# A change to a kernel

A Trainium2 kernel in Tile. Each change is traced through the code before it is run; then its result is given, and at the end why.

## The inputs

From the reference program:

~~~python
kernel_name = 'mk_cond_resid_d1_seqx_r2_324d77'
_drawn_inputs = setup_inputs
def setup_inputs(seed: int=0):
    np.random.seed(seed)
    _w = jnp.asarray
    def _rec_inputs():
        import jax
        import jax.numpy as jnp
        _rk = jax.random.key(seed)
        x = 7.22e-05 + 1 * jax.random.normal(jax.random.fold_in(_rk, 1), (16, 512, 1024), jnp.float32)
        _lenS = 512 - jax.random.randint(jax.random.fold_in(_rk, 7), (16,), 0, max(1, 512 // 4) + 1, jnp.int32)
        _lenS2 = 512 - jax.random.randint(jax.random.fold_in(_rk, 8), (16,), 0, max(1, 512 // 4) + 1, jnp.int32)
        cond_2048 = jax.random.bernoulli(jax.random.fold_in(_rk, 11), 0.5063, (16, 1024)).astype(jnp.float32)
        return (x, cond_2048)
    x, cond_2048 = _rec_inputs()
    def _L0_cond_setup():
        import jax, jax.numpy as jnp
        import numpy as np
        NH = 8
        NEG = -1e+30
        key = jax.random.key(seed)
        k1, k2, k3, k4 = jax.random.split(key, 4)
        B, D, T = (4, 512, 1024)
        x = jax.random.normal(k1, (B, D, T), dtype=jnp.float32)
        mask = jax.random.randint(k2, (B, T), 0, 2).astype(jnp.float32)
        lim = float(np.sqrt(6.0 / (D + D)))
        Wq = jax.random.uniform(k3, (D, D), dtype=jnp.float32, minval=-lim, maxval=lim)
        Wo = jax.random.uniform(k4, (D, D), dtype=jnp.float32, minval=-lim, maxval=lim)
        return {'x': x, 'mask': mask, 'Wq': Wq, 'Wo': Wo}
    _L0_cond_all = _L0_cond_setup()
    _L0_cond_in = {k: v for k, v in _L0_cond_all.items() if k in ('Wq', 'Wo')}
    del _L0_cond_all
    return {'x': x, 'cond_2048': cond_2048, 'L0_cond_Wq': _L0_cond_in['Wq'], 'L0_cond_Wo': _L0_cond_in['Wo']}
def setup_inputs(seed=0):
    import zlib
    import numpy as np
    out = dict(_drawn_inputs(seed))
    spreads = {}
    factors = {}
    for name, (base, spread) in spreads.items():
        noise = np.random.default_rng([zlib.crc32(name.encode()), seed]).standard_normal(out[name].shape)
        drawn = base * np.exp(spread * noise) if base else spread * noise
        out[name] = jnp.asarray(drawn.astype(out[name].dtype))
    for name, factor in factors.items():
        out[name] = (out[name] * factor).astype(out[name].dtype)
    return out
~~~

## The kernel

This version passes the check below. Parts that the changes do not touch are left out, as marked.

~~~python
from contextlib import ExitStack, contextmanager
import numpy as np
import concourse.bacc as bacc
import concourse.bass as bass
import concourse.tile as tile
from concourse import mybir
from concourse.bass_utils import run_bass_kernel_spmd
from concourse.masks import make_identity
F32 = mybir.dt.float32
F32R = mybir.dt.float32r
F16 = mybir.dt.float16
I32 = mybir.dt.int32
AF = mybir.ActivationFunctionType
ALU = mybir.AluOpType
AX = mybir.AxisListType
PS = bass.MemoryType.PSUM
P = 128
D = 512
T = 1024
H = 8
DK = 64
NP = H // 2
DC = D // P
TB = T // P
SCALE = 0.125
NEG = -1.0e30
C = 544
# ... lines 28 to 30 left out
NB = TB + 1
# ... lines 32 to 38 left out
HPO = 300
FIRST = {544: 40, 528: 54, 512: 0}
class Fast:
    def __init__(self, ctx, tc, x, x_nat, mask_t, wq_t, wo_t, out):
        self.tc, self.nc = tc, tc.nc
        self.x, self.x_nat, self.out = x, x_nat, out
        self.B = B = x.shape[0] // T
        self.wide = [512 if b in (0, B - 2, B - 1) else C if b < 5 else 528 for b in range(B)]
        self.kept = [C if b < B - 2 else 512 for b in range(B)]
        pool = lambda name, bufs, **k: ctx.enter_context(tc.tile_pool(name=name, bufs=bufs, **k))
        self.const = pool("const", 1)
        self.one = pool("one", 1)
        self.dram = pool("dram", 8, space=bass.MemoryType.DRAM)
        self.ps_m = pool("ps_m", 2, space=PS)
        self.begun = ExitStack()
        self.ps_0 = self.begun.enter_context(tc.tile_pool(name="ps_0", bufs=2, space=PS))
        self.ps_w = self.begun.enter_context(tc.tile_pool(name="ps_w", bufs=1, space=PS))
        self.context_out, self.left, self.read, self.spots, self.spot_reads = None, [], [], False, []
        self.main = lambda: pool("ps_s", 1, space=PS).tile([P, 6, 512], F32, tag="s", name="pss")
        self.st = {}
        self.scatters = []
        self.exp, self.pool = [], []
        self.paced, self.beat = False, None
        self.urgent, self.spare = [], []
        self.soon = []
        self.w, self.raw = {}, {}
        self.src = {"q": wq_t, "o": wo_t}
        self.setup(mask_t)
    def sb(self, shape, dt, tag, bufs=1):
        return self.one.tile(shape, dt, tag=tag, bufs=bufs, name=tag)
    def pm(self, shape):
        return self.ps_m.tile(shape, F32, tag="m", name="pm")
    def setup(self, mask_t):
        nc, const = self.nc, self.const
        B = self.B
        fixed = self.fixed = lambda name, shape, dt=F32: const.tile(shape, dt, name=name)
        self.mt = fixed("mt", [P, B, TB])
        nc.sync.dma_start(out=self.mt, in_=mask_t)
        self.tri = fixed("tri", [P, P], F16)
        nc.vector.memset(self.tri, 1.0)
        nc.gpsimd.affine_select(out=self.tri, in_=self.tri, pattern=[[1, P]], compare_op=ALU.is_gt, fill=0.0,
                                base=0, channel_multiplier=-1)
        self.on16 = fixed("on16", [P, P], F16)
        nc.vector.memset(self.on16, 1.0)
        def iota(name, shape, pattern, base=0, mult=0, dt=F32):
            t = fixed(name, shape, dt)
            nc.gpsimd.iota(t, pattern=pattern, base=base, channel_multiplier=mult,
                           allow_small_or_imprecise_dtypes=True)
            return t
        self.tok = iota("tok", [P, TB], [[P, TB]], 0, 1)
        self.kk = iota("kk", [P, NB - 1], [[P, NB - 1]], P, 0)
        self.kk_kept = fixed("kk_kept", [P, NB - 1])
        for k, first in ((0, P), (4, C)):
            nc.gpsimd.iota(self.kk_kept[:, k:k + 4], pattern=[[P, 4]], base=first, channel_multiplier=0,
                           allow_small_or_imprecise_dtypes=True)
        self.ionb = iota("ionb", [P, NB], [[1, NB]], 0, 0)
        self.io128 = iota("io128", [P, P], [[1, P]], 0, 0, F16)
        self.ident = fixed("ident", [P, P])
# ... lines 97 to 99 left out
        self.n = fixed("n", [P, B])
        self.lo = fixed("lo", [P, B, TB], F16)
        self.oht = fixed("oht", [P, B, TB, NB], F16)
        self.hit = fixed("hit", [P, B, 5])
        self.npad = fixed("npad", [P, B])
        self.ok = fixed("ok", [P, B])
        self.cap = fixed("cap", [P, B])
        nc.gpsimd.memset(self.cap, float(C))
        for a in (528, 512):
            nc.gpsimd.memset(self.cap[:, self.wide.index(a, 1):], float(a))
        nc.gpsimd.memset(self.cap[:, 0:1], float(self.wide[0]))
# ... lines 111 to 116 stand in the diff
        self.number = iota("number", [P, B], [[1, B]], 0, 0)
        self.place = iota("place", [P, B], [[1, B]], -1, 0)
        nc.gpsimd.memset(self.place[:, 0:1], float(B - 1))
    def setup2(self):
        nc, fixed = self.nc, self.fixed
        self.quad = fixed("quad", [P, HG])
        nc.vector.tensor_reduce(self.quad, self.ident.rearrange("p (r t) -> p r t", r=HG), AX.X, ALU.add)
        self.xh = fixed("xh", [P, DC, CQ], F16)
        self.xl = fixed("xl", [P, DC, CQ], F16)
        for t in (self.xh, self.xl):
            nc.gpsimd.memset(t[:, :, self.wide[0]:self.wide[0] + 2], 0.0)
        self.rcol = [fixed("rcol%d" % k, [P, P]) for k in range(2)]
        self.smcol = [fixed("smcol%d" % k, [P, P]) for k in range(2)]
        for t in self.rcol + self.smcol:
            nc.gpsimd.memset(t, 0.0)
        self.two = fixed("two", [P, DK], F16)
        nc.vector.tensor_tensor(self.two, self.ident[:, :DK], self.ident[:, DK:], ALU.add)
        self.big = fixed("big", [P, self.B + 2 * DC])
        self.par = fixed("par", [P, 2])
        nc.vector.tensor_tensor(self.par, self.quad[:, 0:2], self.quad[:, 2:4], ALU.add)
        self.low = fixed("low", [P, 1])
        nc.vector.tensor_reduce(self.low, self.ident.rearrange("p (r k t) -> p k r t", r=HG, k=2)[:, 1], AX.XY, ALU.add)
        self.sign = fixed("sign", [P, 1])
        nc.vector.tensor_scalar(self.sign, self.low, -2.0, 1.0, ALU.mult, ALU.add)
    def load(self, name, c, half=None, after=None):
        if name not in self.w:
            self.w[name] = tuple(self.fixed("w" + name + k, [P, DC, D], F16) for k in "hl")
        cols = slice(0, D) if half is None else slice(half * D // 2, (half + 1) * D // 2)
        raw = self.sb([P, D], F32, *(("xa", 13) if name == "q" else ("xi", 8)))[:, cols]
        self.once(self.nc.sync.dma_start(out=raw, in_=self.src[name][c * P:(c + 1) * P, cols]), after)
        self.raw[name, c, half] = raw, cols
    def split(self, name, c, half=None):
        nc = self.nc
        raw, cols = self.raw[name, c, half]
        hi, lo = (w[:, c, cols] for w in self.w[name])
        nc.scalar.activation(hi, raw, AF.Copy, scale=SW)
        def rest():
            nc.vector.scalar_tensor_tensor(lo, raw, SW, hi, ALU.mult, ALU.subtract)
        return rest
    def order(self):
        nc, B = self.nc, self.B
        mh = self.given16
        nc.vector.tensor_scalar(mh, self.mt, 0.5, None, ALU.is_gt)
# ... lines 160 to 167 stand in the diff
    def placed(self, b0, b1):
        B, n = self.B, b1 - b0
        at = self.sb([P, n, B], F16, "c", 4)
        self.nc.vector.tensor_tensor(at, self.rank.unsqueeze(1).broadcast_to([P, n, B]),
                                     self.place[:, b0:b1].unsqueeze(2).broadcast_to([P, n, B]), ALU.is_equal)
        return at
    def permute(self, b0, b1):
        nc, B, n = self.nc, self.B, b1 - b0
        at, mh = self.placed(b0, b1), self.given16
        each = self.sb([P, n, TB, B], F16, "hl", 2)
        nc.vector.tensor_tensor(each, at.unsqueeze(2).broadcast_to([P, n, TB, B]),
                                mh.rearrange("p b j -> p j b").unsqueeze(1).broadcast_to([P, n, TB, B]), ALU.mult)
        with nc.allow_low_precision(reason="one of the terms is 0 or 1, the others are 0"):
            nc.vector.tensor_reduce(self.act16[:, b0:b1], each, AX.X, ALU.add)
    def sources(self, b0, b1):
        nc, B, n = self.nc, self.B, b1 - b0
        base = self.base[:, b0:b1]
        who = self.placed(b0, b1)
        nc.vector.tensor_tensor(who, who, self.number.unsqueeze(1).broadcast_to([P, n, B]), ALU.mult)
        nc.vector.tensor_reduce(base, who, AX.X, ALU.add)
        nc.vector.tensor_copy(self.first_row[:, b0:b1], base[0:1, :])
        nc.vector.tensor_scalar(base, base, float(T), None, ALU.mult)
    def active(self, b0, b1):
        mh = self.act16[:, b0:b1]
        self.act = mh, mh
    def slots(self, b0, b1):
        nc = self.nc
        B = b1 - b0
        NC = B * TB
        bs = slice(b0, b1)
        n = self.n[:, bs]
        mb, mh = self.act
        pr = self.pm([P, B, TB])
        nc.tensor.matmul(pr, lhsT=self.tri, rhs=mh, start=True, stop=False)
        for s in range(1, TB):
            nc.tensor.matmul(pr[:, :, s:], lhsT=self.on16, rhs=mh[:, :, :TB - s], start=False, stop=(s == TB - 1))
        pn = self.pm([P, B])
        for j in range(TB):
            self.pe = nc.tensor.matmul(pn, lhsT=self.on16, rhs=mh[:, :, j], start=(j == 0), stop=(j == TB - 1)).ins
        nc.vector.tensor_copy(n, pn)
        base = self.sb([P, B, TB], F32, "sc", 3)
        nc.vector.tensor_tensor(base, self.tok.unsqueeze(1).broadcast_to([P, B, TB]), pr, ALU.subtract)
        nc.vector.tensor_tensor(base, base, n.unsqueeze(2).broadcast_to([P, B, TB]), ALU.add)
        slot = self.sb([P, NC], F32, "sc", 3)
        s3 = slot.rearrange("p (b j) -> p b j", j=TB)
        nc.vector.tensor_tensor(s3, pr, base, ALU.subtract)
        nc.vector.tensor_tensor(s3, s3, mb, ALU.mult)
        nc.vector.tensor_tensor(s3, s3, base, ALU.add)
        far = self.sb([P, NC], F32, "tmp", 2)
        kept = self.kept[b0]
        nc.vector.tensor_scalar(far, slot, float(kept), float(5 * P - kept), ALU.is_ge, ALU.mult)
        nc.vector.tensor_tensor(slot, slot, far, ALU.add)
        ge = self.sb([P, NC, NB - 1], F16, "c", 4)
        nc.vector.tensor_tensor(ge, slot.unsqueeze(2).broadcast_to([P, NC, NB - 1]),
                                self.kk.unsqueeze(1).broadcast_to([P, NC, NB - 1]), ALU.is_ge)
        hi = self.sb([P, NC], F32, "tmp", 2)
        nc.vector.tensor_reduce(hi, ge, AX.X, ALU.add)
        nc.vector.scalar_tensor_tensor(self.lo[:, bs].rearrange("p b j -> p (b j)"), hi, -float(P), slot, ALU.mult, ALU.add)
        oh = self.sb([P, NC, NB], F16, "c", 4)
        nc.vector.tensor_tensor(oh, hi.unsqueeze(2).broadcast_to([P, NC, NB]),
                                self.ionb.unsqueeze(1).broadcast_to([P, NC, NB]), ALU.is_equal)
        for b in range(B):
            nc.vector.tensor_tensor(self.oht[:, b0 + b], oh[:, b * TB:(b + 1) * TB, :],
                                    self.tok.unsqueeze(2).broadcast_to([P, TB, NB]), ALU.mult)
    def slots_of(self, b):
# ... lines 233 to 240 stand in the diff
        nc.vector.tensor_tensor(put, self.tok, free, ALU.mult)
        pn = self.pm([P, 1])
        for j in range(TB):
            nc.tensor.matmul(pn, lhsT=self.on16, rhs=mb[:, j:j + 1], start=(j == 0), stop=(j == TB - 1))
        pr = self.pm([P, TB])
        nc.tensor.matmul(pr, lhsT=self.tri, rhs=mb, start=True, stop=False)
        for s in range(1, TB):
# ... lines 248 to 263 stand in the diff
    def facts_sums(self, b0, b1):
        nc = self.nc
        B = b1 - b0
        bs = slice(b0, b1)
        n, ok = self.n[:, bs], self.ok[:, bs]
        nc.vector.tensor_tensor(self.hit[:, bs], self.slot5.unsqueeze(1).broadcast_to([P, B, 5]),
                                n.unsqueeze(2).broadcast_to([P, B, 5]), ALU.is_lt)
        nc.vector.tensor_tensor(self.npad[:, bs], self.cap[:, bs], n, ALU.subtract)
        t = self.sb([P, B], F32, "sc", 3)
        nc.vector.tensor_scalar(ok, n, float(NMIN), None, ALU.is_ge)
        nc.vector.tensor_tensor(t, n, self.cap[:, bs], ALU.is_le)
        nc.vector.tensor_tensor(ok, ok, t, ALU.mult)
        mb = self.sb([P, B, TB], F32, "sc", 3)
        nc.vector.tensor_scalar(mb, self.mt[:, bs], 0.5, None, ALU.is_gt)
        nc.vector.tensor_tensor(mb, self.mt[:, bs], mb, ALU.is_equal)
        e = self.sb([P, B], F32, "sc", 3)
        nc.vector.tensor_reduce(e, mb, AX.X, ALU.add)
        eh = self.sb([P, B], F16, "eh")
        nc.vector.tensor_copy(eh, e)
        self.whole_masks = eh
    def facts_end(self, b0, b1):
        nc = self.nc
        B = b1 - b0
        ok = self.ok[:, b0:b1]
        t = self.sb([P, B], F32, "sc", 3)
        pe = self.pm([P, B])
        nc.tensor.matmul(pe, lhsT=self.on16, rhs=self.whole_masks, start=True, stop=True)
        nc.vector.tensor_scalar(t, pe, float(T), None, ALU.is_equal)
        nc.vector.tensor_tensor(ok, ok, t, ALU.mult)
    def hot(self, b):
        nc = self.nc
        ol = self.st[b]["ol"] = self.sb([P, TB, P], F16, "tmp", 2)
        lo = self.lo[:, b]
        nc.vector.tensor_tensor(ol, self.io128.unsqueeze(1).broadcast_to([P, TB, P]),
                                lo.unsqueeze(2).broadcast_to([P, TB, P]), ALU.is_equal)
    def index(self, b):
        nc = self.nc
        s = self.st[b]
        ol = s["ol"]
        pi = self.spot(NB)
        for j in range(TB):
            self.pe = self.spotted(nc.tensor.matmul(pi, lhsT=ol[:, j, :], rhs=self.oht[:, b, j, :], start=(j == 0), stop=(j == TB - 1))).ins
        s["idx"] = self.sb([P, NB], I32, "idx", 7)
        base = self.base[:, b:b + 1]
        i = s["at"] = nc.vector.tensor_scalar(s["idx"], pi, base, None, ALU.add).ins
        self.spot_reads += [i] * self.spots
        with self.behind(i):
            group = self.group[b]
            if b == group[-1] and self.kept[b] > 512:
                s["tails"] = self.sb([P, 1], I32, "tails", 3)
                for k, o in enumerate(group):
                    nc.vector.tensor_copy(s["tails"][k * CT:(k + 1) * CT], self.st[o]["idx"][:CT, 4:5])
            s["hr"] = self.sb([P, C - NMIN], F32, "hr", 2)
            A = s["A"] = self.wide[b]
            s["hr"] = s["hr"][:, :A - NMIN]
            nc.vector.tensor_scalar(s["hr"], self.row[:, :A - NMIN], self.n[:, b:b + 1], None, ALU.is_lt)
            s["nh"] = self.sb([P, C - NMIN], F32, "nh", 3)[:, :A - NMIN]
            nc.vector.tensor_scalar(s["nh"], self.row[:, :A - NMIN], self.n[:, b:b + 1], None, ALU.is_ge)
    @contextmanager
    def behind(self, *ins):
        with ExitStack() as st:
            for i in ins:
                st.enter_context(self.tc.issue_after(i))
            yield
    def once(self, dma, after):
        if after is not None:
            self.tc.add_manual_dep(dma.ins, after.name,
                                   mybir.DependencyInfo(mybir.DependencyClass.Sync, mybir.DependencyReason.DATA),
                                   reason="other transfers come first")
    def warm(self, n):
        t = self.ps_w.tile([P, 4, P], F32, tag="av", name="warm")
        with self.behind(self.pe):
            for _ in range(n):
                i = self.nc.tensor.matmul(t, lhsT=self.on16, rhs=self.on16.unsqueeze(1).broadcast_to([P, 4, P]), start=True, stop=True).ins
        self.pe = i
# ... lines 339 to 344 left out
    def needs(self, i, *others):
        for o in others:
            self.tc.add_manual_dep(i, o.name, mybir.DependencyInfo(mybir.DependencyClass.Sync, mybir.DependencyReason.DATA),
                                   reason="the same banks")
    def other_banks(self, i, *others):
        for o in others:
            self.tc.declare_no_dep(i, o, reason="other banks")
    def post(self, transfer, before=None, urgent=True):
# ... lines 353 to 388 left out
            s["xt"] = self.rows(s["idx"][:s["A"] - 512, 4:5], self.sb([P, D], F32, "xt"))
# ... lines 390 to 395 left out
    def load_half(self, b, k, after=None):
# ... lines 397 to 411 left out
        with self.behind(self.last_hl), self.nc.allow_low_precision(reason="float32"):
            self.nc.vector.tensor_reduce(s["ms2"][:, c:c + 1], s["xm"][c], AX.X, ALU.add)
    def load_all(self, b, c, after=None):
# ... lines 415 to 422 left out
        with self.tc.high_priority(offset=HPO):
# ... lines 424 to 439 left out
    def ranges(self):
        nc, B = self.nc, self.B
# ... lines 442 to 446 left out
        least = self.sb([P, 1], F32, "okl")
# ... lines 448 to 450 left out
    def xt(self, b, k):
        nc, s = self.nc, self.st[b]
        A = s["A"]
        n = P if k < 4 else A - 512
        if n:
            x = s["xa"][k] if k < 4 else s["xt"]
            if b == 0:
                pt = self.ps_0.tile([P, 2, D], F32, tag="s", name="pss")[:, 0, :DC * n].rearrange("p (c n) -> p c n", c=DC)
            else:
                pt = self.pm([P, DC, n])
            for c in range(DC):
                self.pe = nc.tensor.transpose(pt[:, c, :], x[:n, c * P:(c + 1) * P], self.ident[:n, :n]).ins
            self.last_xt = self.pe
            self.xsplit((slice(None), slice(None), slice(k * P, k * P + n)), pt)
            self.last_xs = self.xs
        if k == 4 and b:
            if b == 1 or b > 2 and A < self.wide[b - 1] and b not in self.extra:
                at = A + (b > 1)
                for t in (self.xh, self.xl):
                    nc.gpsimd.memset(t[:, :, at:at + 1], 0.0)
            for o, col in [(o, A + 1) for o in [self.extra.get(b)] if o is not None] + [(b, A)] * (b not in self.extra.values()):
                ms = self.sb([P, DC], F32, "ms", 2)
                m = self.st[o]["ms2"].rearrange("p (c h) -> p c h", h=2)
                if b == 1:
                    nc.vector.tensor_tensor(ms, m[:, :, 0], m[:, :, 1], ALU.add)
                nc.vector.tensor_scalar(ms, ms if b == 1 else self.st[o]["ms2"][:, :DC], SX / T, None, ALU.mult)
                self.xsplit((slice(None), slice(None), col), ms, True)
    def query(self, b, e, g):
        nc, s = self.nc, self.st[b]
        if e == 0 and g == 0:
            s["q"] = self.sb([P, DC, CQ], F32, "q")
        A = s["A"]
        cols = slice(0, A // 2) if g == 0 else slice(A // 2, A + 2)
        pq = self.pm([P, A // 2 + 2])[:, :cols.stop - cols.start]
        wh, wl = self.w["q"]
        k = 0
        for c in range(DC):
            for w, xx in ((wh, self.xh), (wh, self.xl), (wl, self.xh)):
                self.beat = nc.tensor.matmul(pq, lhsT=w[:, c, e * P:(e + 1) * P], rhs=xx[:, c, cols],
                                             start=(k == 0), stop=(k == 3 * DC - 1)).ins
                k += 1
        with self.tc.high_priority(offset=HPO):
            nc.scalar.activation(s["q"][:, e, cols], pq, AF.Copy, scale=1.0 / (SX * SW))
        if g:
            q = s["q"][:, e, NMIN:A]
            nc.vector.tensor_tensor(q, q, s["hr"], ALU.mult)
            if b in self.extra:
                o = self.st[self.extra[b]]
                if e == 0:
                    o["mq"] = self.sb([P, DC], F32, "mq", 5)
                nc.vector.tensor_scalar(o["mq"][:, e:e + 1], s["q"][:, e, A + 1:A + 2], SX, None, ALU.mult)
                o["mqs"] = e + 1
    def qsplit(self, b, e):
        nc, s = self.nc, self.st[b]
        A = s["A"]
        q = s["q"][:, e, :A]
        full = self.sb([P, 3, C], F16, "hl", 2)
        hl = full[:, :, :A]
# ... lines 509 to 511 left out
        S = C if A > 512 else A
        if A < S:
            nc.vector.tensor_copy(full[:, :, A:], full[:, :, 512:A])
            hl = full
        xx = self.sb([P, 4, C], F16, "xx", 5)[:, :, :S]
        def spread():
            lo, up = slice(0, DK), slice(DK, P)
# ... lines 519 to 526 left out
        sq = self.sb([P, H, DK], F32, "tmp", 2)[:, :v.shape[1]]
# ... lines 528 to 534 left out
    def value(self, b, e):
        nc, s = self.nc, self.st[b]
        if e == 0:
            s["sd"] = self.sb([P, DC, H], F32, "sd")
        pv = self.pm([P, 4, P])
        for k in range(4):
            if b == 0:
                nc.tensor.transpose(pv[:, k, :], s["q"][:, e, k * P:(k + 1) * P], self.ident)
            else:
                for h in range(2):
                    nc.tensor.matmul(pv[:, k, h * DK:(h + 1) * DK], lhsT=s["xx"][e][:, 2 * h, k * P:(k + 1) * P],
                                     rhs=self.two, start=True, stop=True)
        v = self.sb([P, 4, P], F32, "v", 6)
        with self.tc.high_priority(offset=HPO):
            nc.scalar.copy(v, pv)
        s["v"].append(v)
        self.squares(v.rearrange("p k (h d) -> p (k h) d", h=2), s["sd"][:, e, :], e < 2 if b == 0 else e == 0, b == 0)
# ... lines 552 to 566 left out
        v = self.sb([P, HG, DK], F32, "tmp", 2)
# ... lines 568 to 596 left out
        with self.tc.high_priority(offset=HPO):
# ... lines 598 to 607 left out
        with self.tc.high_priority(offset=HPO):
# ... lines 609 to 629 left out
    def tail_scores(self, b, p):
        nc, s = self.nc, self.st[b]
        A = s["A"]
        CH = A // 2
        if True:
            pt = self.ps[:, 0:2]
            for a in range(2):
                for g in range(2):
                    for r in range(HG):
                        xx, k = s["xx"][2 * p + r // 2], r % 2
                        self.beat = nc.tensor.matmul(pt[r * CT:(r + 1) * CT, g, :CH], lhsT=xx[:, 2 * k, 512:C],
                                                     rhs=xx[:, 2 * k + a, g * CH:(g + 1) * CH],
                                                     start=(a == 0), stop=(a == 1)).ins
                        self.other_banks(self.beat, self.left[0], self.left[3])
            t = self.sb([P, C], F32, "p", 12)[:, :A]
            self.left.append(nc.scalar.activation(t.rearrange("p (g c) -> p g c", g=2), pt[:, :, :CH], AF.Exp,
                                                  bias=s["nm"][p][:, HG:], scale=SCALE, accum_out=s["zt"][:, p:p + 1]).ins)
            hi = self.sb([P, C], F32R, "c", 4)[:, :A]
            lo = t.bitcast(F32R)
            nc.vector.tensor_copy(hi, t)
            nc.vector.tensor_tensor(lo, t, hi.bitcast(F32), ALU.subtract)
            def spread():
                s["pt"] = self.sb([P, 2, C], F32R, "pt")[:, :, :A]
                half = slice(0, DK), slice(DK, P)
                for k in range(2):
                    nc.sync.dma_start(out=s["pt"][half[k], k, :].bitcast(F32), in_=hi[half[k]].bitcast(F32))
                    nc.sync.dma_start(out=s["pt"][half[1 - k], k, :].bitcast(F32), in_=lo[half[k]].bitcast(F32))
            self.later(spread)
    def scores(self, b, p, u):
        nc, s = self.nc, self.st[b]
        A = s["A"]
# ... lines 661 to 665 left out
        first = FIRST[A]
        places = [(k, 2 * u + i, first + (2 * k + i) * A) for k in range(2) for i in range(2)]
        last = []
        out = self.context_out
        calls, lanes = [], ([], [])
        for j, (k, i, at) in enumerate(places):
# ... lines 672 to 674 left out
            for c0, c1 in zip(cuts, cuts[1:]):
                cols = slice(c0 - at, c1 - at)
                calls.append((c0, c1, xx[:, 2 * k, rows], xx[:, 2 * k + 1, cols]))
                if j == 1 and c0 == 1024:
                    calls.append((c0, c1, xx[:, 2 * k, rows], xx[:, 2 * k, cols]))
                else:
# ... lines 681 to 690 stand in the diff
            if out and banks[n] < 4:
                self.other_banks(m.ins, out)
# ... lines 693 to 712 stand in the diff
        A = s["A"]
        CH = A // 2
        ps = s["p"].pop(p)
        pav = self.ps[:, 4:6, 240:240 + CH]
        first = []
        exps = self.left if after else []
        for g in (1, 0):
            cols = slice(g * CH, (g + 1) * CH)
            for i in range(3, -1, -1):
                for k in (1, 0):
# ... lines 723 to 730 stand in the diff
        self.spot_reads = []
    def attend_tail(self):
        b, p, pav, exps = self.pend
        exps = exps and self.left
        nc, s = self.nc, self.st[b]
        A = s["A"]
        CH = A // 2
        for g in (1, 0):
            for k in range(2 if A == C else 1 if A > 512 else 0):
                with self.tc.high_priority(offset=HPO):
                    mm = nc.tensor.matmul(pav[:, g], lhsT=s["vt"][p // 2][:, k, p % 2 * 2:p % 2 * 2 + 2, :],
                                          rhs=s["pt"][:, p % 2, g * CH:(g + 1) * CH], start=False, stop=(k == 1 or A < C))
                self.other_banks(mm.ins, *exps[1 - g:])
        c = self.sb([P, C], F32, "c", 4)
        with self.tc.high_priority(offset=HPO):
            self.context_out = nc.scalar.copy(c[:, :A].rearrange("p (g c) -> p g c", g=2), pav).ins
        s["c"].append(c)
    def recip(self, b, p):
        self.recip_sums(b, p)
        self.recip_rows(b, p)
    def recip_sums(self, b, p):
        nc, s = self.nc, self.st[b]
        hs, g = slice(2 * p, 2 * p + 2), p // 2
        corr = s["corr"][g]
        r = self.rcol[p % 2][:, :10]
        m = r.rearrange("p (h k) -> p h k", k=5)
        nc.vector.tensor_tensor(m[:, :, :4], s["z"][:, hs, :],
                                corr[:, p % 2 * 2:p % 2 * 2 + 2].unsqueeze(2).broadcast_to([P, 2, 4]), ALU.subtract)
# ... lines 759 to 765 left out
        nc.vector.tensor_tensor(m, m, self.hit[:, b, :].unsqueeze(1).broadcast_to([P, 2, 5]), ALU.mult)
    def recip_rows(self, b, p):
# ... lines 768 to 774 left out
        with self.tc.high_priority(offset=HPO):
            self.recip = nc.vector.tensor_copy(rr, pt[:10]).ins
# ... lines 777 to 779 left out
        A = s["A"]
        rb = self.sb([P, C], F32, "rb", 2)[:, :A]
        for k in range(2):
            nc.sync.dma_start(out=rb[k * DK:(k + 1) * DK, :], in_=rd[5 * k:5 * k + 5, :].rearrange("k t -> (k t)")[:A]
                              .unsqueeze(0).broadcast_to([DK, A]))
        s.setdefault("rb", {})[p] = rb
    def norm_part(self, b, p, cols):
# ... lines 787 to 790 left out
        if n < cols.stop:
            t = s["c"][p][:, n:cols.stop]
            nc.vector.scalar_tensor_tensor(t, s["nh"][:, n - NMIN:cols.stop - NMIN], s["mq"][:, p:p + 1], t, ALU.mult, ALU.add)
# ... lines 794 to 796 left out
    def norm(self, b, p):
# ... lines 798 to 801 left out
        if p == 0:
            s["ch"] = self.sb([P, NP, 512], F16, "ch", 2) if b < self.B - 1 else self.xh[:, :, :512]
            s["cl"] = self.sb([P, NP, 512], F16, "cl", 2) if b < self.B - 1 else self.xl[:, :, :512]
# ... lines 805 to 814 left out
        A = s["A"]
# ... lines 816 to 827 left out
    def product(self, ch, cl, cols, po=None, es=range(DC)):
# ... lines 829 to 832 left out
        for e in es:
            for k, (a, w) in enumerate(((ch, wh), (ch, wl), (cl, wh))):
                mm = nc.tensor.matmul(po[:cols.stop - cols.start], lhsT=a[:, e, cols], rhs=w[:, e, :],
# ... lines 836 to 844 left out
        with self.tc.high_priority(offset=HPO):
# ... lines 846 to 862 left out
        us = self.sb([P, D], F32, "tmp", 2)
# ... lines 864 to 874 left out
    def rest(self, b, j):
        s = self.st[b]
        def add():
# ... lines 878 to 896 left out
    def last(self, b):
# ... lines 898 to 917 left out
        half = s["A"] // 2
        self.norm_part(b, 3, slice(0, half))
# ... lines 920 to 922 left out
        self.norm_part(b, 3, slice(half, 2 * half))
# ... lines 924 to 927 left out
    def run(self, flag):
        B = self.B
        L = lambda f, *a: lambda: f(*a)
        S = [(p, i) for p in range(NP) for i in range(4)]
# ... lines 932 to 934 left out
        def xt(n):
            return [(0.45, L(self.xt, n, c)) for c in range(4)] + [(0.25, L(self.xt, n, 4))]
        def query(n, e, g):
            u = [(1.37, L(self.query, n, e, g))]
            return u + [(0, L(self.qsplit, n, e))] if g else u
        def value(n, e):
            return [(0.45, L(self.value, n, e))]
# ... lines 942 to 952 left out
        for i, e in enumerate(ends):
            g = list(range(ends[i - 1] + 1 if i else 0, e + 1))
            for k, b in enumerate(g):
# ... lines 956 to 960 left out
        assert sorted(sum(self.told.values(), [])) == list(range(B)) and sum(rests.values(), []) == list(range(B))
        for b in range(2):
            self.start(b)
        for c in range(DC):
            self.load("q", c, 0)
        for c in range(DC):
            self.load("q", c, 1)
        halves = [self.split("q", c, h) for h in range(2) for c in range(DC)]
        wide = []
        def wide_high(c):
            with self.behind(*self.exp):
# ... lines 972 to 998 stand in the diff
            with self.behind(self.pe):
                self.xt(0, k)
            self.warm(2)
# ... lines 1002 to 1010 stand in the diff
            with self.behind(self.last_hl):
                wide[c]()
        def range_w(name, c):
            with self.behind(self.last_hl):
                self.range_w(name, c)
# ... lines 1016 to 1026 stand in the diff
        with self.behind(self.st[0]["top"]):
            for _, f in query(0, 2, 1)[1:]:
                f()
        first_top = self.st[0]["top"]
        self.begun.close()
        self.ps = self.main()
        def apart(f, *a):
            def run():
                with self.behind(first_top):
# ... lines 1036 to 1040 left out
        if True:
            stack = ExitStack()
            for b in range(B + 1):
# ... lines 1044 to 1050 left out
                free, sums, rows, third, tail, rest = {}, [], [], [], [], []
                if b:
                    sums, rows, third = [(0, L(self.recip_sums, o, 3))], [(0.1, L(self.recip_rows, o, 3))], [(0, L(self.norm, o, 3))]
                if n < B:
                    if b in tails:
                        free[0] = [L(self.late, o, 4)]
                        tail = [(2.6, L(self.project_tail, o))] + [(0, L(self.spread, x)) for x in rests[b] if x in self.told[o]]
                    for x in rests.get(b, []):
                        free.setdefault(0, []).extend(L(self.late, x, j) for j in range(5, 9))
# ... lines 1060 to 1066 left out
                if n < B:
                    q, x, v = (lambda e, g: query(n, e, g)), xt(n), (lambda e: [(0.25, L(self.value, n, e))])
# ... lines 1069 to 1071 left out
                    hot, index = ([(c, L(f, b + 2))] if ahead else [] for f, c in ((self.hot, 0), (self.index, 0.2)))
# ... lines 1073 to 1075 left out
                    if b:
                        pre = [(0, L(f, *g)) for g in new[0] for f in (self.permute, self.active)]
                        post = [(0.3, L(self.slots, *g)) for g in new[0]] + [(0, L(self.facts_sums, *g)) for g in new[1]]
                        end = [(0.1, L(self.facts_end, *g)) for g in new[1]]
                        plan = {(0, 0): sums + x[:2], (0, 1): x[2:4],
                                (3, 0): rows + x[4:] + q(0, 0) + second, (3, 1): pre + q(0, 1) + carry, (4, 0): value(b, 3),
                                (5, 1): vt(b, 1) + pk(b, 1), (6, 0): post,
                                (7, 0): third + q(1, 0) + tp(b, 1), (7, 1): q(1, 1) + P_(0) + bt(b, 1), (8, 0): tc(0) + v(0) + end + rng[:2],
                                (10, 0): tv(0) + tail + q(2, 0), (11, 0): hot + rng[2:] + early,
                                (12, 0): q(2, 1), (12, 1): index + P_(1) + v(1), (13, 0): take[:3],
                                (14, 1): rest + pk(n, 0), (16, 0): P_(2) + take[3:], (16, 1): q(3, 0) + tp(n, 0) + q(3, 1),
                                (17, 0): bt(n, 0) + v(2) + tc(1) + [(0, L(self.means, n))]}
                        carry = P_(3)
                    else:
# ... lines 1090 to 1098 stand in the diff
                                (14, 0): tv(0) + rng[2:] + take[:3], (14, 1): v(1) + q(3, 0) + pk(n, 0),
                                (16, 0): q(3, 1) + tp(n, 0) + take[3:], (16, 1): bt(n, 0),
                                (17, 0): v(2) + tc(1) + [(0, L(self.means, n))]}
                else:
                    places = [("xi", 8), ("xa", 13)]
                    come = [[L(self.late, x, j, *places[k % 2]) for j in range(5, 9)] for k, x in enumerate(rests[b])]
                    leave = [[L(self.rest, x, j) for j in range(5, 9)] for x in rests[b]]
                    free[0] = come[0]
                    for c, l in zip(come[1:] + [[]], leave):
                        free[0] += c + l
                    plan = {(0, 0): sums + [(0, L(self.spread, x)) for x in rests[b]], (1, 1): second, (3, 0): rows + carry + value(b, 3) + pk(b, 1),
                            (7, 0): third + tp(b, 1) + P_(0) + bt(b, 1), (11, 0): P_(1), (13, 0): P_(2), (14, 1): [(0, self.ranges)],
                            (16, 1): P_(3)}
                if b in (1, 2):
# ... lines 1113 to 1119 stand in the diff
                        free.setdefault(c, []).append(L(wide_rest, c))
                if b + 2 < B:
                    if b + 2 not in self.st:
                        self.start(b + 2)
                for k, x in enumerate([x for x in (b + 2, self.extra.get(b + 2)) if x is not None and x < B]):
                    if x > b + 2:
                        self.start(x)
                    elif b + 2 in self.extra.values():
                        continue
                    for c in range(DC):
                        at = 3 * c + k + (0 if b else 4)
                        free.setdefault(at, []).append(L(self.load_all, x, c, None if b else first_top))
                        free.setdefault(at + (2 if b + 2 in self.extra else 4), []).append(L(self.sum_all, x, c, b == 0 and x == 1))
                def fill(st, half):
                    for _, f in plan.get((st, half), []):
                        f()
                for st, (p, i) in enumerate(S):
                    soon, self.soon = self.soon, []
                    for f in soon + free.get(st, []):
                        f()
                    if i is not None and i % 2 == 0:
# ... lines 1141 to 1153 left out
                    if i == 3:
                        todo.append(lambda after=None, b=b, p=p: self.attend(b, p, after))
                        if p < 3:
                            free.setdefault(st + 1, []).append(L(self.recip_sums, b, p))
                            free.setdefault(st + 2, []).append(L(self.recip_rows, b, p))
                            if p < 2:
                                free.setdefault(min(st + 8, N - 1), []).append(L(self.norm, b, p))
# ... lines 1161 to 1163 left out
        self.nc.vector.tensor_reduce(bad, self.ok[0:1, :], AX.X, ALU.add)
        self.nc.vector.tensor_scalar(flag, bad, -1.0, float(B), ALU.mult, ALU.add)
def general_batch(tc, pools, consts, b, x, mask, out):
# ... lines 1167 to 1170 left out
    xt = big.tile([P, TB, D], F32, name="g_xt")
    nc.sync.dma_start(out=xt, in_=x[bs].rearrange("o (j p) d -> p (o j) d", p=P))
    cm = big.tile([P, T], F32, name="g_cm")
    nc.scalar.dma_start(out=cm, in_=mask[bs].broadcast_to([P, T]))
    rm = small.tile([P, TB], F32, name="g_rm")
    with nc.allow_non_contiguous_dma(reason="mask by token"):
# ... lines 1177 to 1260 left out
def attention_kernel(tc, x, x_nat, mask_t, mask, wq_t, wo_t, out):
    nc = tc.nc
    B = x.shape[0] // T
    with tc.tile_pool(name="flag", bufs=1) as fp:
# ... lines 1265 to 1269 left out
        with tc.If(bad > 0):
            first = nc.vector.memset(flag, 0)
            for i in fast.scatters:
                tc.add_manual_dep(first.ins, i.name, mybir.DependencyInfo(mybir.DependencyClass.Sync, mybir.DependencyReason.DATA),
                                  reason="the rows are written again")
            general(tc, x, mask, wq_t, wo_t, out, B)
def arrays_of(x, cond_2048, L0_cond_Wq, L0_cond_Wo):
    B = x.shape[0]
# ... lines 1278 to 1293 left out
    B, d, t = x.shape
    return np.ascontiguousarray(np.transpose(r.results[0]["y_out"].reshape(B, t, d), (0, 2, 1)))
~~~

## The check

Each version is built for the chip and then run in the instruction-level simulator with its race detector on. The run must end, and the outputs must be finite and agree with the reference within bounds. A version can fail by a data race, a semaphore race, a deadlock, NaN or inf, wrong values, a read of memory that it has not written, or a refusal by the build. The simulator fills memory that was never written with NaN and refuses most reads of bytes that still belong to an earlier tile. Tile gives a tile its slot at its first write; tiles of one tag take their slots in the order in which the code first writes them, while other ready work may be reordered; a deadlock over slots is found when the kernel is built.

## Change 1, to the kernel above

~~~diff
--- before.py
+++ after.py
@@ -111,6 +111,7 @@
         self.given16 = fixed("given16", [P, B, TB], F16)
         self.act16 = fixed("act16", [P, B, TB], F16)
         self.rank = fixed("rank", [P, B])
+        self.least = fixed("least", [P, 1])
         self.base = fixed("base", [P, B])
         self.first_row = fixed("first_row", [1, B], I32)
         self.qt = fixed("qt", [P, 2, HG, CT])
@@ -160,8 +161,17 @@
         pn = self.pm([P, B])
         for j in range(TB):
             nc.tensor.matmul(pn, lhsT=self.on16, rhs=mh[:, :, j], start=(j == 0), stop=(j == TB - 1))
-        key = self.sb([P, B], F32, "sc", 3)
+        key = self.fixed("key", [P, B])
         nc.vector.scalar_tensor_tensor(key, pn, 32.0, self.number, ALU.mult, ALU.add)
+        self.key = key
+        nc.vector.tensor_reduce(self.least, key, AX.X, ALU.min)
+        each = self.sb([P, TB, B], F16, "hl", 2)
+        nc.vector.scalar_tensor_tensor(each, key.unsqueeze(1).broadcast_to([P, TB, B]), self.least,
+                                       mh.rearrange("p b j -> p j b"), ALU.is_equal, ALU.mult)
+        with nc.allow_low_precision(reason="one of the terms is 0 or 1, the others are 0"):
+            nc.vector.tensor_reduce(self.act16[:, 0], each, AX.X, ALU.add)
+    def ranks(self):
+        nc, B, key = self.nc, self.B, self.key
         more = self.sb([P, B, B], F16, "c", 4)
         nc.vector.tensor_tensor(more, key.unsqueeze(1).broadcast_to([P, B, B]), key.unsqueeze(2).broadcast_to([P, B, B]), ALU.is_gt)
         nc.vector.tensor_reduce(self.rank, more, AX.X, ALU.add)
@@ -233,8 +243,8 @@
         nc = self.nc
         n = self.n[:, b:b + 1]
         mb = self.act16[:, b]
-        whole, half = self.sb([P, 7, TB], F32, "c", 4), self.sb([P, TB, 2 * NB], F16, "c", 4)
-        free, sign, put, base, slot, hi, far = (whole[:, k] for k in range(7))
+        whole, half = self.sb([P, 8, TB], F32, "c", 4), self.sb([P, TB, 2 * NB], F16, "c", 4)
+        free, sign, put, base, slot, hi, far, lo = (whole[:, k] for k in range(8))
         ge, oh = half[:, :, :NB - 1], half[:, :, NB:]
         nc.vector.tensor_scalar(free, mb, -1.0, 1.0, ALU.mult, ALU.add)
         nc.vector.tensor_scalar(sign, mb, 2.0, -1.0, ALU.mult, ALU.add)
@@ -248,16 +258,25 @@
             self.pe = nc.tensor.matmul(pr[:, s:], lhsT=self.on16, rhs=mb[:, :TB - s], start=False, stop=(s == TB - 1)).ins
         nc.vector.tensor_copy(n, pn)
         nc.vector.scalar_tensor_tensor(base, free, n, put, ALU.mult, ALU.add)
+        if b == 0:
+            who = self.base[:, 0:1]
+            nc.vector.scalar_tensor_tensor(who, n, -32.0, self.least, ALU.mult, ALU.add)
+            nc.vector.tensor_copy(self.first_row[:, 0:1], who[0:1, :])
+            nc.vector.tensor_scalar(who, who, float(T), None, ALU.mult)
         nc.vector.tensor_tensor(slot, sign, pr, ALU.mult)
         nc.vector.tensor_tensor(slot, slot, base, ALU.add)
         nc.vector.tensor_tensor(ge, slot.unsqueeze(2).broadcast_to([P, TB, NB - 1]),
                                 self.kk_kept.unsqueeze(1).broadcast_to([P, TB, NB - 1]), ALU.is_ge)
         nc.vector.scalar_tensor_tensor(far, ge[:, :, 4], float(5 * P - C), slot, ALU.mult, ALU.add)
         nc.vector.tensor_reduce(hi, ge, AX.X, ALU.add)
-        nc.vector.scalar_tensor_tensor(self.lo[:, b], hi, -float(P), far, ALU.mult, ALU.add)
+        nc.vector.scalar_tensor_tensor(lo, hi, -float(P), far, ALU.mult, ALU.add)
+        ol = self.st[b]["ol"] = self.sb([P, TB, P], F16, "tmp", 2)
         nc.vector.tensor_tensor(oh, hi.unsqueeze(2).broadcast_to([P, TB, NB]),
                                 self.ionb.unsqueeze(1).broadcast_to([P, TB, NB]), ALU.is_equal)
-        nc.vector.tensor_tensor(self.oht[:, b], oh, self.tok.unsqueeze(2).broadcast_to([P, TB, NB]), ALU.mult)
+        for j in range(TB):
+            nc.vector.tensor_scalar(ol[:, j], self.io128, lo[:, j:j + 1], None, ALU.is_equal)
+            if j == 2:
+                nc.vector.tensor_tensor(self.oht[:, b], oh, self.tok.unsqueeze(2).broadcast_to([P, TB, NB]), ALU.mult)
     def facts(self, b0, b1):
         self.facts_sums(b0, b1)
         self.facts_end(b0, b1)
@@ -681,10 +700,10 @@
                     lanes[k].append((c0, c1, h[:, rows], h[:, cols]))
         for j in range(max(map(len, lanes))):
             calls += [l[j] for l in lanes if j < len(l)]
-        opening = b == 0 and p == 0 and u == 0
-        if opening:
+        alone = b == 0
+        if alone and p == 0 and u == 0:
             calls.sort(key=lambda c: c[0] // (2 * A))
-        banks = [c[0] // 512 for c in calls]
+        banks, mms = [c[0] // 512 for c in calls], []
         for n, (c0, c1, w, x) in enumerate(calls):
             with self.behind(*last), self.tc.high_priority(offset=HPO if n else 0):
                 m = nc.tensor.matmul(flat[:, c0:c1], lhsT=w, rhs=x, start=banks[n] not in banks[:n], stop=banks[n] not in banks[n + 1:])
@@ -693,20 +712,31 @@
             elif out and banks[n] not in banks[:n]:
                 self.needs(m.ins, out)
             self.other_banks(m.ins, *self.spot_reads)
-            if n == 0 and self.left:
+            if alone and self.left:
+                own = (1, 2, 3, 0)[banks[n]]
+                if banks[n] not in banks[:n]:
+                    self.needs(m.ins, self.left[own])
+                self.other_banks(m.ins, *(e for k, e in enumerate(self.left) if k != own))
+            elif n == 0 and self.left:
                 self.needs(m.ins, *self.left)
             last = [m.ins]
+            mms.append(m.ins)
         self.beat = last[0]
-        self.left, self.context_out = [], None
+        self.left, self.context_out, self.reach = [], None, A
+        done = sorted(range(4), key=lambda j: len(banks) - banks[::-1].index(j)) if alone else (3, 0, 1, 2)
         ps = {}
-        for j in (0, 1, 2, 3) if opening else (3, 0, 1, 2):
+        for j in done:
             k, i, at = places[j]
             t = self.sb([P, C], F32, "p", 12)[:, :A]
             e = nc.scalar.activation(t, flat[:, at:at + A], AF.Exp, bias=s["nm"][p // 2][:, p % 2 * 2 + k:p % 2 * 2 + k + 1],
                                      scale=SCALE, accum_out=s["z"][:, 2 * p + k, i:i + 1]).ins
             self.exp = [e]
             self.left.append(e)
+            if alone:
+                self.other_banks(e, *(m for m, bank in zip(mms, banks) if bank != j))
             ps[k, i] = t
+        if alone:
+            self.left = [self.left[done.index(j)] for j in (3, 0, 1, 2)]
         s.setdefault("p", {}).setdefault(p, {}).update(ps)
     def attend(self, b, p, after=None):
         nc, s = self.nc, self.st[b]
@@ -723,8 +753,8 @@
                     with self.behind(*(first or ([after] if after else []))), self.tc.high_priority(offset=HPO):
                         mm = nc.tensor.matmul(pav[k * DK:(k + 1) * DK, g], lhsT=s["v"][p][:, i, k * DK:(k + 1) * DK],
                                               rhs=ps[k, i][:, cols], start=(i == 3), stop=(i == 0 and A == 512))
-                    self.other_banks(mm.ins, *exps[1 - g:])
-                    if g == 0 and i == 3:
+                    self.other_banks(mm.ins, *exps[(1 - g) * (self.reach > 512):])
+                    if g == 0 and i == 3 and self.reach > 512:
                         self.needs(mm.ins, *exps[:1])
                     first = first or [mm.ins]
         self.pend = b, p, pav, exps
@@ -972,27 +1002,16 @@
                 wide.append(self.split("o", c))
         with self.tc.high_priority(offset=HPO):
             self.order()
-            self.permute(0, 1)
-            self.active(0, 1)
-            self.sources(0, 2)
             self.slots_of(0)
-            self.hot(0)
-        self.warm(6)
+        self.warm(5)
         self.index(0)
         for j in range(4):
             self.gather(0, j)
-        self.warm(5)
+        self.warm(13)
         with self.behind(self.st[0]["at"], self.pe):
-            with self.tc.high_priority(offset=HPO):
-                self.permute(1, 2)
-                self.active(1, 2)
-                self.slots_of(1)
             for f in halves:
                 f()
-            with self.tc.high_priority(offset=HPO):
-                self.sources(2, B)
             self.setup2()
-        self.warm(13)
         for i in range(DC):
             self.load_half(0, i)
         for k in range(3):
@@ -1002,9 +1021,14 @@
             if k == 2:
                 for i in range(DC, 2 * DC):
                     self.load_half(0, i, self.pe)
+        def slots1():
+            with self.behind(self.last_xs):
+                self.ranks()
+                self.permute(1, 2)
+                self.slots_of(1)
+                self.sources(1, B)
         def index1():
             with self.behind(self.last_xs):
-                self.hot(1)
                 self.index(1)
         g1 = [(0, L(self.gather, 1, j)) for j in range(5)]
         def wide_rest(c):
@@ -1016,11 +1040,11 @@
         def shift0():
             with self.tc.high_priority(offset=HPO):
                 self.shift(0, 0)
-        first = query(0, 0, 0) + xt(0)[3:] + [(0, L(self.facts, 0, 2))] + query(0, 1, 0) + query(0, 0, 1)
+        first = query(0, 0, 0) + xt(0)[3:] + query(0, 1, 0) + [(0, slots1)] + query(0, 0, 1)
         sums0 = [(0, L(self.sum_half, 0, k)) for k in range(2 * DC)]
         split1 = query(0, 1, 1)[1:]
-        first += [(0, index1)] + sums0[:4] + value(0, 0) + g1[:1] + query(0, 1, 1)[:1] + g1[1:2]
-        first += value(0, 1) + split1 + sums0[4:] + query(0, 2, 0) + g1[2:3] + query(0, 2, 1)[:1] + g1[3:4]
+        first += sums0[:4] + value(0, 0) + query(0, 1, 1)[:1] + [(0, index1), (0, L(self.facts, 0, 2))]
+        first += value(0, 1) + split1 + sums0[4:] + query(0, 2, 0) + query(0, 2, 1)[:1]
         first += [(0, shift0)]
         for _, f in first:
             f()
@@ -1090,9 +1114,9 @@
                         pre = [(0, L(f, *g)) for g in new[0] for f in (self.permute, self.active)]
                         post = [(0.3, L(self.slots, *g)) for g in new[0]]
                         rng0 = [(0, apart(self.range_x, 0, c)) for c in range(DC)]
-                        plan = {(0, 0): g1[4:] + query(0, 3, 0) + value(0, 2) + rng0,
+                        plan = {(0, 0): g1 + query(0, 3, 0) + value(0, 2) + rng0,
                                 (3, 0): query(0, 3, 1) + x[:1] + value(0, 3) + pk(b, 1),
-                                (5, 0): x[1:3], (5, 1): x[3:],
+                                (5, 0): x[1:4], (5, 1): x[4:],
                                 (7, 0): tp(b, 1) + q(0, 0) + bt(b, 1) + q(0, 1), (8, 1): pre + q(1, 0),
                                 (9, 1): post, (11, 0): hot + q(1, 1),
                                 (12, 0): tc(0) + v(0) + rng[:2] + q(2, 0), (13, 0): index + q(2, 1),
@@ -1113,7 +1137,7 @@
                     plan[12, 1] += [(0, L(range_w, " oq"[b], c)) for c in range(DC)]
                 if b == 0:
                     for c in range(DC):
-                        free.setdefault(2, []).append(L(self.load, "o", c))
+                        free.setdefault(4, []).append(L(self.load, "o", c, None, first_top))
                         free.setdefault((9, 10, 16, 17)[c], []).append(L(wide_high, c))
                 if b == 1:
                     for c in range(DC):
~~~

### Trace

1. Hunks in order.
- setup: new fixed tile `least` [P,1].
- `order`: `key` moves from tag "sc" to a fixed tile; `least` and `act16[:, 0]` are formed there; the rank part becomes `ranks()`.
- `slots_of`: `whole` grows to 8 rows, `lo` is a local row, batch 0 gets `base`/`first_row`, and `ol` (tag "tmp") is built here.
- `scores`: for b == 0, per-bank edges between matmuls and exps; new `self.reach`; `left` is reordered.
- `attend`: edges to exps depend on `reach`.
- `run`: start-up order, `slots1`, later gathers of batch 1, later loads of "o" with `first_top`.

2. Does batch position 0 still name the same source? `place[:, 0]` is B-1, and `rank` counts the keys greater than one's own, so rank B-1 is the smallest key. `key` = 32*count + number. With B = 16 the numbers are 0 to 15, so keys are distinct, and at most 32*1024+15, exact in fp32. `key == least` is thus one-hot, and `each` sums to one mask. Output [P,TB] matches a reduce of [P,TB,B] over X. The fp16 reduce stands inside `allow_low_precision`. The product reads SBUF only; the one PSUM operand `pn` is read by the earlier instruction alone, which the Trainium skill's PSUM page permits (one PSUM tensor input).

3. `base` for position 0: `who = n * -32 + least` gives the number, since `n` is the same count from the same 0/1 mask. `tensor_copy(n, pn)` stands above it. `first_row[:, 0:1]` is copied before the multiply by T, as in `sources`. So `index(0)`, which adds `self.base[:, 0:1]`, and the batch-0 loads have their writers first.

4. Positions 1 to 15: `sources(1, B)` runs in `slots1`. Who reads `base[1]` or `first_row[1:]` earlier? `index1` follows `slots1` in `first`; `load_all` begins in the main loop. `load_half` is called with 0 only. `rank` is written in `ranks()` just before `permute(1, 2)`. `key` is a fixed tile, so it lives that long. `active(1, 2)` only set `self.act`, which `slots` reads after its own `active`.

5. `lo` and `ol`. `kk_kept` is 128, 256, 384, 512, 544, 672, 800, 928. Slot 0: hi 0, lo 0. Slot 543: hi 4, lo 31. Slot 544: far 640, hi 5, lo 0. Slot 1023: far 1119, hi 8, lo 95. All integers, and fp32 scalar against fp16 `io128` is exact. Each `ol[:, j]` is [P,128] with scalar `lo[:, j:j+1]`; j = 0 to 7 covers TB. `oht` is written once, after j == 2, and the matmuls of `index` come later in the code. `self.lo[:, 0:2]` now has no writer; its printed reader, `hot`, is called for b + 2 onward, whose `lo` comes from `slots`. `self.st[b]` must exist: `self.start(b)` for 0 and 1 precedes.

6. Could the longer life of `ol(1)` deadlock tag "tmp" (two slots)? `ol(0)` is freed after `index(0)`. Then `ol(1)` is written in `slots1`, and `value(0, 0)` takes one `sq` in the other slot before `index1`. The printed part of `squares` takes a single "tmp" tile, freed on its own. `ol(1)` needs only PE matmuls to be freed, and they wait for no later "tmp" tile. No cycle shows. Tag "c": `more`, `at`, `whole`, `half`, `who` are transient, four slots. Tag "hl": `each` tiles are transient.

7. PSUM tag "m", two slots: query(0,1,0), `pn`, `pr`, query(0,0,1). `pn` needs `act16[:, 1]` from the Vector chain, which hangs only on `last_xs` and on `key`. `last_xs` comes from xt(0,3), earlier on the PE queue; xt(0,4) does nothing as A = 512. `pr` is read by `slot`, which needs `base` from `n` and `put`. Nothing here waits for query(0,0,1). `index1` is a later spot. It closes without a cycle.

8. `self.pe` for `warm(5)`: last set in `slots_of`, the `pr` loop. `behind(self.st[0]["at"], self.pe)` follows `index(0)`, which sets "at". `facts(0, 2)` moves behind `index1`; it reads `n[:, 0:2]`, both written by then. Its outputs `hit` and `npad`: the printed reader of `hit` is `recip_sums`, in the loop. The readers of `npad` lie in left-out lines; value(0,0) and the query steps show none, and `shift0` comes after.

9. Banks for b == 0. A = 512, FIRST is 0, so place j starts at 512*j and occupies bank j exactly. `done` orders places by last use in `banks`. On a normal turn exps follow that order, then `left` becomes [exp3, exp0, exp1, exp2]. Next turn `own = (1, 2, 3, 0)[bank]`: bank 0 to exp0, bank 3 to exp3. Right. The first matmul of each bank needs that exp; later matmuls of that bank follow in PE order. Pairs declared free touch different banks, which the Trainium skill's PSUM page measures as clean.

10. Exps: `other_banks(e, ...)` frees `e` only from matmuls with `bank != j`; the edges to its own bank's matmuls stay. First call (p 0, u 0): `left` is empty, the branch is skipped. Last turn of b 0 to first of b 1: `alone` is false, `needs(m.ins, *self.left)` with four exps at n == 0. Good; `tail_scores` uses left[0] and left[3] only for a batch with A > 512.

11. `attend`: pav is banks 4 and 5, columns 240 on. `reach` is the width of the scores that filled `left`, set in the same assignment, before any attend. With reach 544, places end at 40+2176 = 2216, in bank 4, so g = 0 (bank 4) keeps exps[0] as a dependency. With reach 528 the end is 2166, also bank 4. With reach 512 the end is 2048: no exp touches bank 4, so dropping that need is sound, and exps[0:] is freed for both g. Attend of batch 0's last pair during batch 1 sees reach 544 and batch 1's exps. The copy that reads pav (`context_out`) is not among `exps`, so its ordering with the new writes is not declared away.

12. Batch 1 gathers: all five are in (0, 0) before xt at (3,0), (5,0), (5,1): x[:1], x[1:4], x[4:] cover five with none twice. query(1,0,0) at (7,0) follows. Tag "xa" keeps its code order: eight q halves, batch 0, batch 1. Loads of "o" at 4 are appended before `load_all` at 4, the "xi" order is unchanged, and `wide_high` first reads at 9. Arguments `(c, None, first_top)` fit `load(name, c, half, after)`, and `first_top` is already passed so to `load_all`.

13. Space: `key` and `least` add about 64 and 32 bytes a partition, less if "sc" matters; the total cannot be formed.

14. Weighing. No printed line breaks data or order. The riskiest new access is a batch-0 matmul that overwrites one bank while three exps still read the others; `self.needs(m.ins, self.left[own])` with the reorder `(3, 0, 1, 2)` closes it. Residual risk lies in left-out lines (the spot helpers, readers of `npad`) and in space. The forecast is a pass.

Verdict before the run: it passes the check (chance of passing: 77 in 100).

### Result

The version passed the check.

## Why change 1 passed

A near version failed with a data race:

~~~text
PsumBankConflict: PSUM bank conflict (core 0): PE WRITE(pss_615) and the earlier Activation READ(pss_615) both use PSUM bank 6, partitions 64-95, and nothing orders them: the earlier instruction is Activation instruction #101 and engine PE is only synchronized with Activation instructions through #98.
Prior Instruction I-1395 : ACT Activation wait:S[PE_49]>=512 out=[dt.float32@p_1394_set:[[544, 128], [1, 544]], dt.float32@z_1376_set+5:[[32, 128], [1, 1]]] in=[dt.float32@pss_615_set+1672:[[3072, 128], [1, 544]], dt.float32@nm_1335_set+1:[[5, 128], [1, 1]], 0.125, 0] func=ActivationFunctionType.Exp  update:S[Activation_49]++1
[cut]
~~~

From that version to this one:

~~~diff
--- before.py
+++ after.py
@@ -55,5 +55,4 @@
         self.ps_w = self.begun.enter_context(tc.tile_pool(name="ps_w", bufs=1, space=PS))
         self.context_out, self.left, self.read, self.spots, self.spot_reads = None, [], [], False, []
-        self.copied = None
         self.main = lambda: pool("ps_s", 1, space=PS).tile([P, 6, 512], F32, tag="s", name="pss")
         self.st = {}
@@ -724,5 +723,5 @@
             mms.append(m.ins)
         self.beat = last[0]
-        self.left, self.context_out = [], None
+        self.left, self.context_out, self.reach = [], None, A
         done = sorted(range(4), key=lambda j: len(banks) - banks[::-1].index(j)) if alone else (3, 0, 1, 2)
         ps = {}
@@ -755,9 +754,7 @@
                         mm = nc.tensor.matmul(pav[k * DK:(k + 1) * DK, g], lhsT=s["v"][p][:, i, k * DK:(k + 1) * DK],
                                               rhs=ps[k, i][:, cols], start=(i == 3), stop=(i == 0 and A == 512))
-                    self.other_banks(mm.ins, *exps[(1 - g) * (A > 512):])
-                    if g == 0 and i == 3 and A > 512:
+                    self.other_banks(mm.ins, *exps[(1 - g) * (self.reach > 512):])
+                    if g == 0 and i == 3 and self.reach > 512:
                         self.needs(mm.ins, *exps[:1])
-                    if i == 3 and A == 512 and self.copied:
-                        self.needs(mm.ins, self.copied)
                     first = first or [mm.ins]
         self.pend = b, p, pav, exps
@@ -777,5 +774,5 @@
         c = self.sb([P, C], F32, "c", 4)
         with self.tc.high_priority(offset=HPO):
-            self.copied = self.context_out = nc.scalar.copy(c[:, :A].rearrange("p (g c) -> p g c", g=2), pav).ins
+            self.context_out = nc.scalar.copy(c[:, :A].rearrange("p (g c) -> p g c", g=2), pav).ins
         s["c"].append(c)
     def recip(self, b, p):
~~~

The riskiest place is `attend`, where `other_banks` removes edges between the context matmuls and the exps of the newest scores. Those exps can belong to the next batch: batch 0's last attend can run beside batch 1's scores.

With A = 544 the fourth place starts at 40 + 3*544 = 1672, the `+1672` in the message, and ends at 2216. Columns 2048 to 2215 lie in bank 4 of `pss`. `pav` is `self.ps[:, 4:6, 240:240 + CH]`, so its g = 0 half writes that bank at other columns. The bytes are disjoint but the bank is shared. The Trainium skill's page on PSUM says that two engines on one bank and quadrant collide even at disjoint columns.

The near version tested `A > 512` with the attending batch's own A. For batch 0 that is 512, so `exps[0:]` was declared free and `needs(mm.ins, *exps[:1])` was skipped. The message shows a PE write unordered against a 544-wide exp, in bank 6, partitions 64-95. The write is likely a k = 1, g = 0 context matmul.

Here `self.reach` is set to the A of the scores that filled `left`. At reach 544 the exp in `exps[0]`, place 3, keeps its edge and the `needs`. At reach 512 the places end at 2048, so nothing enters bank 4.

On a chip. No chip run of this version is shown, and a pass in the simulator leaves that open.

The trace in hindsight. The forecast was right. Step 11 decided it: it computed the ends 2216, 2166 and 2048 and named "Attend of batch 0's last pair during batch 1", the pairing that the near version's message points to. Step 14 then ranked the batch-0 bank edges as the riskiest access instead. Step 6 (the one "tmp" tile in `squares`), step 8 (readers of `npad`), step 10 (`tail_scores` only for A > 512) and step 12 (order on "xa" and "xi") rested partly on left-out lines. In the check the pass settles the doubts about space, slot deadlock and the moved `facts`.

To carry over. When a change drops dependency edges between matmuls and exps by a width test, check that the width is that of the batch whose exps hold the banks, especially at the turn where one batch's context runs beside the next batch's scores.
